# Graph-layer row projection: the per-head attention-term products shared between two engines, with separate completion semaphores

A Trainium2 kernel in raw Bass, reviewed for correctness before it was run.

## The reference

~~~python
import numpy as np
import jax
import jax.numpy as jnp
def _softmax(x, axis=-1):
    return jax.nn.softmax(x, axis=axis)
def _gelu(x):
    return jax.nn.gelu(x, approximate=True)
def _silu(x):
    return jax.nn.silu(x)
def _sigmoid(x):
    return jax.nn.sigmoid(x)
def _layernorm(x, axis=-1, eps=1e-5):
    m = jnp.mean(x, axis=axis, keepdims=True)
    v = jnp.var(x, axis=axis, keepdims=True)
    return (x - m) / jnp.sqrt(v + eps)
def _scatter_add(tgt, idx, src, axis=0):
    return tgt.at[idx].add(src)
def _segment_sum(src, seg, n):
    return jax.ops.segment_sum(src, seg, n)
kernel_name = 'mk_adj_preln_d2_adj_512_a20f2c'
def setup_inputs(seed: int = 0):
    np.random.seed(seed)
    _w = jnp.asarray
    def _rec_inputs():
        import jax
        import jax.numpy as jnp
        _gk = jax.random.key(seed)
        x = -0.0002928 + 1 * jax.random.normal(jax.random.fold_in(_gk, 1), (4096, 512), jnp.float32)
        _a = jax.random.bernoulli(jax.random.fold_in(_gk, 2), 0.00390625, (4096, 4096))
        _a = jnp.logical_or(_a, jnp.swapaxes(_a, -1, -2))
        _a = jnp.logical_or(_a, jnp.eye(4096, dtype=bool))
        _af = _a.astype(jnp.float32)
        _af = _af * jax.random.uniform(jax.random.fold_in(_gk, 3), (4096, 4096), jnp.float32, 0.05, 1)
        adj = _af
        return x, adj
    x, adj = _rec_inputs()
    def _L0_gnn_setup():
        import jax, jax.numpy as jnp
        import numpy as np
        N = 8192
        D = 512
        key = jax.random.key(seed)
        k_h, k_a, k_q, k_k, k_v = jax.random.split(key, 5)
        H = jax.random.normal(k_h, (N, D), dtype=jnp.float32)
        A = jax.random.uniform(k_a, (N, N), dtype=jnp.float32)
        W_Q = jax.random.uniform(k_q, (D, D), dtype=jnp.float32)
        W_K = jax.random.uniform(k_k, (D, D), dtype=jnp.float32)
        W_V = jax.random.uniform(k_v, (D, D), dtype=jnp.float32)
        return {'H': H, 'A': A, 'W_Q': W_Q, 'W_K': W_K, 'W_V': W_V}
    _L0_gnn_all = _L0_gnn_setup()
    _L0_gnn_in = {k: v for k, v in _L0_gnn_all.items() if k in ('W_Q', 'W_K', 'W_V', )}
    del _L0_gnn_all
    def _L1_gnn_setup():
        import jax, jax.numpy as jnp
        import numpy as np
        N, DIN, F, H = (4096, 512, 64, 8)
        EPS = float(np.finfo(np.float64).eps)
        key = jax.random.key(seed)
        ks = jax.random.split(key, 6)
        scale_k = (6.0 / (DIN + F)) ** 0.5
        scale_a = (6.0 / (F + 1)) ** 0.5
        return {'x': jax.random.normal(ks[0], (N, DIN), jnp.float32), 'adj': jax.random.normal(ks[1], (N, N), jnp.float32), 'kernels': jax.random.uniform(ks[2], (H, DIN, F), jnp.float32, -scale_k, scale_k), 'attn_self': jax.random.uniform(ks[3], (H, F), jnp.float32, -scale_a, scale_a), 'attn_neigh': jax.random.uniform(ks[4], (H, F), jnp.float32, -scale_a, scale_a), 'biases': jnp.zeros((H, F), jnp.float32)}
    _L1_gnn_all = _L1_gnn_setup()
    _L1_gnn_in = {k: v for k, v in _L1_gnn_all.items() if k in ('kernels', 'attn_self', 'attn_neigh', 'biases', )}
    del _L1_gnn_all
    return {
        "x": x,
        "adj": adj,
        "L0_gnn_W_Q": _L0_gnn_in["W_Q"],
        "L0_gnn_W_K": _L0_gnn_in["W_K"],
        "L0_gnn_W_V": _L0_gnn_in["W_V"],
        "L1_gnn_kernels": _L1_gnn_in["kernels"],
        "L1_gnn_attn_self": _L1_gnn_in["attn_self"],
        "L1_gnn_attn_neigh": _L1_gnn_in["attn_neigh"],
        "L1_gnn_biases": _L1_gnn_in["biases"],
    }
def reference(x, adj, L0_gnn_W_Q, L0_gnn_W_K, L0_gnn_W_V, L1_gnn_kernels, L1_gnn_attn_self, L1_gnn_attn_neigh, L1_gnn_biases):
    import jax
    import jax.numpy as jnp
    def _L0_gnn_ref(H, A, W_Q, W_K, W_V):
        import jax, jax.numpy as jnp
        import numpy as np
        N = 8192
        D = 512
        scale = 1.0 / jnp.sqrt(jnp.asarray(H.shape[1], dtype=H.dtype))
        HQ = H @ W_Q
        HK = H @ W_K
        scores = jnp.einsum('nd,md->nm', HQ, HK)
        scores = scores * A * scale
        attn = jax.nn.softmax(scores, axis=1)
        return attn @ (H @ W_V)
    def _L1_gnn_ref(x, adj, kernels, attn_self, attn_neigh, biases):
        import jax, jax.numpy as jnp
        import numpy as np
        N, DIN, F, H = (4096, 512, 64, 8)
        EPS = float(np.finfo(np.float64).eps)
        mask = (adj > 0).astype(x.dtype)
        outs = []
        for h in range(kernels.shape[0]):
            feats = x @ kernels[h]
            a_s = feats @ attn_self[h]
            a_n = feats @ attn_neigh[h]
            diff = a_s[:, None] - a_n[None, :]
            dense = jnp.exp(-(diff * diff)) * mask
            dense = dense / (dense.sum(axis=1, keepdims=True) + EPS)
            outs.append(dense @ feats + biases[h])
        out = jnp.concatenate(outs, axis=-1)
        return jax.nn.relu(out)
    h = jnp.maximum(_layernorm(x, axis=-1), 0.0)
    x = x + _L0_gnn_ref(h, adj, L0_gnn_W_Q, L0_gnn_W_K, L0_gnn_W_V)
    h = jnp.maximum(_layernorm(x, axis=-1), 0.0)
    x = x + _L1_gnn_ref(h, adj, L1_gnn_kernels, L1_gnn_attn_self, L1_gnn_attn_neigh, L1_gnn_biases)
    return x
_drawn_inputs = setup_inputs
def setup_inputs(seed=0):
    import zlib
    import numpy as np
    out = dict(_drawn_inputs(seed))
    spreads = {'L1_gnn_biases': (0.0, 0.8)}
    factors = {'L0_gnn_W_Q': 8.0,
     'L0_gnn_W_K': 7.871,
     'L1_gnn_kernels': 8.0,
     'L1_gnn_attn_self': 8.0,
     'L1_gnn_attn_neigh': 8.0}
    for name, (base, spread) in spreads.items():
        noise = np.random.default_rng([zlib.crc32(name.encode()), seed]).standard_normal(out[name].shape)
        drawn = base * np.exp(spread * noise) if base else spread * noise
        out[name] = jnp.asarray(drawn.astype(out[name].dtype))
    for name, factor in factors.items():
        out[name] = (out[name] * factor).astype(out[name].dtype)
    return out
~~~

## The kernel before

This version passed the check below.

Parts that the change does not touch are left out, as marked.

~~~python
from contextlib import ExitStack
import numpy as np
import concourse.bass as bass
from concourse import mybir
ALU = mybir.AluOpType
ACT = mybir.ActivationFunctionType
AX = mybir.AxisListType
F32 = mybir.dt.float32
F16 = mybir.dt.float16
P = 128
N, D = 4096, 512
HEADS, F = 8, 64
BLOCKS = N // P
DT = D // P
CHUNK = 512
CHUNKS = N // CHUNK
TPC = CHUNK // P
LN_EPS = 1e-5
SUM_EPS = float(np.finfo(np.float64).eps)
P_SCALE = 2.0 ** 15
G_TOP = 1024.0
LEAST = 1e-30
M_TOP = 1024.0
W_TOP = 64.0
GROUPS = 2
GH = HEADS // GROUPS
MC = 1024
FX = GH * F + GH
QUERY, GRAPH = "query", "graph"
class RowBlock:
    def __init__(self, pair, offset):
        self.number = 2 * pair + offset
        self.parity = offset % 2
        self.pair = pair + offset // 2
def ge(eng, sem, value):
    if isinstance(value, int) and value <= 0:
        return
    eng.wait_ge(sem, value)
# ... lines 39 to 50 left out
def open_allocator(nc, stack, prefix):
    def sb(name, shape, dt=F32):
        return stack.enter_context(nc.sbuf_tensor(prefix + name, shape, dt))
    def ps(name, shape=(P, CHUNK)):
        return stack.enter_context(nc.psum_tensor(prefix + name, list(shape), F32))
    def sem(name):
        return stack.enter_context(nc.semaphore(prefix + name))
    return sb, ps, sem
def make_identity(nc, ident):
    with nc.semaphore("ident_zeroed") as zeroed, nc.semaphore("ident_done") as done, nc.Block() as block:
# ... lines 61 to 67 left out
def prepare_weights(nc, ident, wqT, wkT, wv, wvT, m_parts, v_parts, m_unit, v_unit):
    with ExitStack() as stack:
        sb, ps, sem = open_allocator(nc, stack, "m_")
        wq_sb = sb("wq", [P, DT, D])
        wk_sb = sb("wk", [P, DT, D])
        wvT_sb = sb("wvT", [P, DT, D])
        wv_sb = sb("wv", [P, DT, D])
        m_sb = sb("m", [P, DT, D])
        m_top = sb("m_top", [P, 1])
        m_diagonal = sb("m_diagonal", [P, P])
        m_inverse = sb("m_inverse", [P, 1])
        top = sb("top", [P, DT])
        unit = sb("unit", [P, DT])
        diagonal = sb("diagonal", [P, DT, P])
        ones = sb("ones", [P, P])
        scale = sb("scale", [P, D])
        psM, psW, psTop = [ps("psM0"), ps("psM1")], ps("psW"), ps("psTop")
        m_step, m_spread, parts_step = sem("m_step"), sem("m_spread"), sem("parts_step")
        loaded, product, copied = sem("loaded"), sem("product"), sem("copied")
        wv_loaded, ones_ready = sem("wv_loaded"), sem("ones_ready")
        top_ready, unit_ready, diagonal_ready = sem("top_ready"), sem("unit_ready"), sem("diagonal_ready")
        spread, scale_ready, wv_scaled, v_unit_ready = sem("spread"), sem("scale_ready"), sem("wv_scaled"), sem("v_unit_ready")
        block = stack.enter_context(nc.Block())
        @block.sync
        def _(sp):
            sp.dma_start(wq_sb[:, :, :], wqT.rearrange("(t p) n -> p t n", p=P)).then_inc(loaded, 16)
            sp.dma_start(wk_sb[:, :, :], wkT.rearrange("(t p) n -> p t n", p=P)).then_inc(loaded, 16)
            sp.dma_start(wvT_sb[:, :, :], wvT.rearrange("(t p) n -> p t n", p=P)).then_inc(wv_loaded, 16)
            sp.dma_start(wv_sb[:, :, :], wv.rearrange("(t p) n -> p t n", p=P)).then_inc(wv_loaded, 16)
        @block.gpsimd
        def _(pool):
            pool.memset(ones[:, :], 1.0).then_inc(ones_ready, 1)
        @block.tensor
        def _(pe):
            pe.wait_ge(loaded, 32)
            for rows in range(DT):
                ge(pe, copied, rows - 1)
                for t in range(DT):
                    mm = pe.matmul(psM[rows % 2][:, :], wq_sb[:, t, rows * P:(rows + 1) * P], wk_sb[:, t, :],
                                   start=(t == 0), stop=(t == DT - 1))
                mm.then_inc(product, 1)
            pe.wait_ge(ones_ready, 1)
            pe.wait_ge(diagonal_ready, DT)
            for t in range(DT):
                mm = pe.matmul(psW[:, t * P:(t + 1) * P], ones[:, :], diagonal[:, t, :], start=True, stop=True)
            mm.then_inc(spread, 1)
            pe.wait_ge(m_step, 2)
            pe.matmul(psTop[:, 0:P], ones[:, :], m_diagonal[:, :], start=True, stop=True).then_inc(m_spread, 1)
        @block.scalar
        def _(act):
# ... lines 118 to 122 left out
        def _(dve):
            dve.wait_ge(wv_loaded, 32)
            dve.tensor_reduce(top[:, :], wvT_sb[:, :, :], AX.X, ALU.max, apply_absolute_value=True
                              ).then_inc(top_ready, 1)
            dve.wait_ge(top_ready, 1)
            dve.tensor_scalar(unit[:, :], top[:, :], LEAST, 1.0 / W_TOP, ALU.max, ALU.mult).then_inc(unit_ready, 1)
            dve.wait_ge(unit_ready, 1)
            for t in range(DT):
                dve.tensor_scalar(diagonal[:, t, :], ident[:, :], unit[:, t:t + 1], None, ALU.mult
                                  ).then_inc(diagonal_ready, 1)
            dve.wait_ge(spread, 1)
            dve.reciprocal(scale[:, :], psW[:, :]).then_inc(scale_ready, 1)
            dve.tensor_scalar(v_unit[:, :], psW[:, :], 1.0 / P_SCALE, None, ALU.mult).then_inc(v_unit_ready, 1)
            dve.wait_ge(scale_ready, 1)
            dve.tensor_tensor(wv_sb[:, :, :], wv_sb[:, :, :], scale[:, :].unsqueeze(1).broadcast_to([P, DT, D]),
                              ALU.mult).then_inc(wv_scaled, 1)
            dve.wait_ge(wv_scaled, 1)
            dve.tensor_copy(v_parts[:, 0, :, :], wv_sb[:, :, :]).then_inc(parts_step, 1)
            dve.wait_ge(parts_step, 1)
# ... lines 142 to 144 left out
            dve.tensor_reduce(m_top[:, :], m_sb[:, :, :].rearrange("p t n -> p (t n)"), AX.X, ALU.max,
                              apply_absolute_value=True).then_inc(m_step, 1)
            dve.wait_ge(m_step, 1)
            dve.tensor_scalar(m_diagonal[:, :], ident[:, :], m_top[:, :], None, ALU.mult).then_inc(m_step, 1)
            dve.wait_ge(m_spread, 1)
            dve.tensor_reduce(m_top[:, :], psTop[:, 0:P], AX.X, ALU.max, apply_absolute_value=True
                              ).then_inc(m_step, 1)
            dve.wait_ge(m_step, 3)
            dve.tensor_scalar(m_top[:, :], m_top[:, :], LEAST, 1.0 / M_TOP, ALU.max, ALU.mult).then_inc(m_step, 1)
            dve.wait_ge(m_step, 4)
            dve.tensor_scalar(m_unit[:, :], m_top[:, :], float(D) ** -0.5, None, ALU.mult).then_inc(m_step, 1)
            dve.reciprocal(m_inverse[:, :], m_top[:, :]).then_inc(m_step, 1)
            dve.wait_ge(m_step, 6)
            dve.tensor_scalar(m_parts[:, 0, :, :], m_sb[:, :, :], m_inverse[:, :], None, ALU.mult
                              ).then_inc(parts_step, 1)
            dve.wait_ge(parts_step, 3)
            dve.scalar_tensor_tensor(out=m_parts[:, 1, :, :], in0=m_sb[:, :, :], scalar=m_inverse[:, :],
                                     in1=m_parts[:, 0, :, :], op0=ALU.mult, op1=ALU.subtract
                                     ).then_inc(parts_step, 1)
            dve.wait_ge(v_unit_ready, 1)
            dve.wait_ge(parts_step, 4)
def project_rows(nc, kind, ident, rows, weights, res):
    query = kind == QUERY
    with ExitStack() as stack:
# ... lines 169 to 182 left out
        x_loaded = [sem("x_loaded0"), sem("x_loaded1")]
        w_loaded = sem("w_loaded")
        dve_stat = sem("dve_stat")
        var_ready, std_ready = sem("var_ready"), sem("std_ready")
# ... lines 187 to 191 left out
            gunit = sb("gunit", [P, 1])
            ginv = sb("ginv", [P, 1])
            gs = sb("gs", [P, D])
            gT = sb("gT", [P, 2, 2, D], F16)
            hT = sb("hT", [P, 2, 2, D], F16)
            hT_kept = sem("hT_kept")
            psG = ps("psG")
            psV = [ps("psV0"), ps("psV1")]
            v_ready, v_high, v_low = sem("v_ready"), sem("v_high"), sem("v_low")
            held_v = sem("held_v")
            g_step = sem("g_step")
            gs_ready, gT_ready = sem("gs_ready"), sem("gT_ready")
            gT_high, gT_low = sem("gT_high"), sem("gT_low")
            hT_high, hT_low = sem("hT_high"), sem("hT_low")
        else:
            hT = sb("hT", [P, 2, D])
            asn = sb("asn", [P, 2, D])
            fx = sb("fx", [P, 2, GROUPS, FX])
            s_all = sb("s_all", [P, HEADS, BLOCKS])
            sT = sb("sT", [P, 2, P])
            prod = sb("prod", [P, 2, D])
            feats_copied, prod_ready, s_ready = sem("feats_copied"), sem("prod_ready"), sem("s_ready")
            record_ready = sem("record_ready")
            sT_ready, sT_copied, s_stored = sem("sT_ready"), sem("sT_copied"), sem("s_stored")
        held, held_store = sem("held"), sem("held_store")
        block = stack.enter_context(nc.Block())
        x_rows = rows.rearrange("(b p) d -> b p d", p=P)
        @block.sync
        def _(sp):
            if not query:
                sp.dma_start(weights, res["w_dram"].rearrange("(t p) n -> p t n", p=P)).then_inc(w_loaded, 16)
                for i, name in enumerate(("attn_self", "attn_neigh")):
                    sp.dma_start(asn[:, i, :], res[name].partition_broadcast(P)).then_inc(w_loaded, 16)
            def step(at):
                b = at(0)
                ge(sp, h_ready, b.number - 1)
                sp.dma_start(xin[:, b.parity, :], x_rows[b.number]).then_inc(x_loaded[b.parity], 16)
            pipeline(sp, step, 0)
        @block.scalar
        def _(act):
            def step(at):
                b, a, z = at(0), at(1), at(2)
                if b:
                    act.wait_ge(var_ready, b.number + 1)
                    act.activation(std[:, :], var[:, :], ACT.Sqrt).then_inc(std_ready, 1)
                if a:
                    act.wait_ge(hT_ready, a.number + 1)
                    ge(act, v_ready if query else y_ready, a.number - 1)
                    if query:
                        ge(act, hT_kept, 2 * (a.number - 1))
                        act.activation(hT[:, a.parity, 0, :], psT[a.parity][:, :], ACT.Copy).then_inc(hT_high, 1)
                    else:
                        act.activation(hT[:, a.parity, :], psT[a.parity][:, :], ACT.Copy).then_inc(hT_copied, 1)
                if z and query:
                    act.wait_ge(v_ready, z.number + 1)
                    hold(act, held_v)
                    act.activation(res["v_hi"][:, z.number, :], psV[z.parity][:, :], ACT.Copy).then_inc(v_high, 1)
                if z and not query:
                    act.wait_ge(y_ready, z.number + 1)
                    ge(act, stored[z.parity], 16 * z.pair)
                    act.activation(fx[:, z.parity, :, 0:GH * F],
                                   psY[z.parity][:, :].rearrange("p (g f) -> p g f", g=GROUPS),
                                   ACT.Copy).then_inc(feats_copied, 1)
                if b:
                    act.wait_ge(norm_ready, b.number + 1)
                    ge(act, hT_ready, b.number - 1)
                    act.activation(h[:, b.parity, :], xin[:, b.parity, :], ACT.Relu,
                                   bias=shift[:, b.parity:b.parity + 1],
                                   scale=rstd[:, b.parity:b.parity + 1]).then_inc(h_ready, 1)
                if z and query:
                    act.wait_ge(gT_ready, z.number + 1)
                    ge(act, stored[z.parity], 16 * z.pair)
                    act.activation(gT[:, z.parity, 0, :], psG[:, :], ACT.Copy).then_inc(gT_high, 1)
            pipeline(act, step, 2)
# ... lines 266 to 273 left out
        def _(pe):
            ge(pe, w_loaded, 0 if query else 48)
            def product(ps, row, parts, ready):
                passes = ((0, 0), (0, 1), (1, 0))
                for i, (h_part, w_part) in enumerate(passes):
# ... lines 279 to 282 left out
                    for t in range(DT):
                        mm = pe.matmul(ps[row.parity][:, :], hT[:, row.parity, h_part, t * P:(t + 1) * P],
                                       parts[:, w_part, t, :], start=(i == 0 and t == 0),
                                       stop=(i == len(passes) - 1 and t == DT - 1))
                mm.then_inc(ready, 1)
            def step(at):
                a, z = at(1), at(2)
                if a:
                    pe.wait_ge(h_ready, a.number + 1)
                    ge(pe, hT_low if query else hT_copied, a.number - 1)
                    for t in range(DT):
                        mm = pe.transpose(psT[a.parity][:, t * P:(t + 1) * P], h[:, a.parity, t * P:(t + 1) * P],
                                          ident[:, :])
                    mm.then_inc(hT_ready, 1)
                if z and query:
                    ge(pe, v_low, z.number - 1)
                    product(psV, z, res["v_parts"], v_ready)
                    pe.wait_ge(gs_ready, z.number + 1)
                    ge(pe, gT_low, z.number)
                    for t in range(DT):
                        mm = pe.transpose(psG[:, t * P:(t + 1) * P], gs[:, t * P:(t + 1) * P], ident[:, :])
                    mm.then_inc(gT_ready, 1)
                if a and query:
                    ge(pe, gs_ready, a.number - 1)
                    product(psY, a, weights, y_ready)
                if a and not query:
                    pe.wait_ge(hT_copied, a.number + 1)
                    ge(pe, feats_copied, a.number - 1)
                    for t in range(DT):
                        mm = pe.matmul(psY[a.parity][:, :], hT[:, a.parity, t * P:(t + 1) * P], weights[:, t, :],
# ... lines 313 to 315 left out
            if not query:
                pe.wait_ge(s_ready, BLOCKS)
                pe.wait_ge(hT_copied, BLOCKS)
                s_cols = s_all[:, :, :].rearrange("p h b -> p (h b)")
                for half in range(2):
                    pe.transpose(psT[0][:, half * P:(half + 1) * P], s_cols[:, half * P:(half + 1) * P],
                                 ident[:, :]).then_inc(sT_ready, 1)
        @block.gpsimd
        def _(pool):
            def step(at):
                a, z = at(1), at(2)
                if a and query:
                    for part, (ready, kept) in enumerate(((hT_high, "hT_hi"), (hT_low, "hT_lo"))):
                        pool.wait_ge(ready, a.number + 1)
                        pool.tensor_copy(res[kept][:, :, a.number, :],
                                         hT[:, a.parity, part, :].rearrange("p (t q) -> p t q", t=DT)
                                         ).then_inc(hT_kept, 1)
                if z and query:
                    pool.wait_ge(gT_low, z.number + 1)
                    pool.wait_ge(gT_high, z.number + 1)
                    hold(pool, held_store)
                    pool.dma_start(res["g_dram"][z.number], gT[:, z.parity, :, :]).then_inc(stored[z.parity], 16)
                if z and not query:
                    pool.wait_ge(feats_copied, z.number + 1)
                    pool.wait_ge(record_ready, z.number + 1)
                    hold(pool, held_store)
                    pool.dma_start(res["fx_dram"][z.number], fx[:, z.parity, :, :]).then_inc(stored[z.parity], 16)
            pipeline(pool, step, 2)
            if query:
                pool.wait_ge(hT_kept, 2 * BLOCKS)
                pool.wait_ge(v_low, BLOCKS)
            for s in stored:
                pool.wait_ge(s, 16 * BLOCKS // 2)
        @block.vector
        def _(dve):
            SMALL = 6
            def variance(b):
                n = b.number
                dve.wait_ge(x_loaded[b.parity], 16 * (b.pair + 1))
                dve.bn_stats(stats[:, :], xin[:, b.parity, :]).then_inc(dve_stat, 1)
                dve.wait_ge(dve_stat, SMALL * n + 1)
                hold(dve, held)
                dve.bn_aggr(mv[:, :], stats[:, :]).then_inc(dve_stat, 1)
                dve.wait_ge(dve_stat, SMALL * n + 2)
                dve.tensor_scalar(var[:, :], mv[:, 1:2], LN_EPS, None, ALU.add).then_inc(var_ready, 1)
            def norm(b):
# ... lines 362 to 365 left out
                dve.scalar_tensor_tensor(out=vrr[:, :], in0=r0[:, :], scalar=var[:, :], in1=r0[:, :],
                                         op0=ALU.mult, op1=ALU.mult).then_inc(dve_stat, 1)
                dve.wait_ge(dve_stat, SMALL * n + 4)
                dve.tensor_scalar(corr[:, :], vrr[:, :], -0.5, 1.5, ALU.mult, ALU.add).then_inc(dve_stat, 1)
                dve.wait_ge(dve_stat, SMALL * n + 5)
                dve.tensor_tensor(rstd[:, b.parity:b.parity + 1], r0[:, :], corr[:, :], ALU.mult).then_inc(dve_stat, 1)
                dve.wait_ge(dve_stat, SMALL * n + 6)
                dve.scalar_tensor_tensor(out=shift[:, b.parity:b.parity + 1], in0=mv[:, 0:1], scalar=-1.0,
                                         in1=rstd[:, b.parity:b.parity + 1],
                                         op0=ALU.mult, op1=ALU.mult).then_inc(norm_ready, 1)
            def scale_g(z):
                n = z.number
                dve.wait_ge(y_ready, n + 1)
                ge(dve, gs_ready, n)
                dve.tensor_reduce(gtop[:, :], psY[z.parity][:, :], AX.X, ALU.max,
                                  apply_absolute_value=True).then_inc(g_step, 1)
                dve.wait_ge(g_step, 3 * n + 1)
                dve.tensor_scalar(gunit[:, :], gtop[:, :], LEAST, 1.0 / G_TOP, ALU.max, ALU.mult).then_inc(g_step, 1)
                dve.wait_ge(g_step, 3 * n + 2)
                dve.tensor_tensor(res["row_scale"][:, bass.ds(n, 1)], gunit[:, :], res["m_unit"][:, :], ALU.mult)\
                   .then_inc(res["row_scale_ready"], 1)
                dve.reciprocal(ginv[:, :], gunit[:, :]).then_inc(g_step, 1)
                dve.wait_ge(g_step, 3 * n + 3)
                ge(dve, gT_ready, n)
                dve.tensor_scalar(gs[:, :], psY[z.parity][:, :], ginv[:, :], None, ALU.mult).then_inc(gs_ready, 1)
            def split_hT(a):
                dve.wait_ge(hT_high, a.number + 1)
                dve.tensor_tensor(hT[:, a.parity, 1, :], psT[a.parity][:, :], hT[:, a.parity, 0, :],
                                  ALU.subtract).then_inc(hT_low, 1)
            def split_v(z):
                dve.wait_ge(v_high, z.number + 1)
                dve.tensor_tensor(res["v_lo"][:, z.number, :], psV[z.parity][:, :], res["v_hi"][:, z.number, :],
                                  ALU.subtract).then_inc(v_low, 1)
            def split_g(z):
                dve.wait_ge(gT_high, z.number + 1)
                dve.tensor_tensor(gT[:, z.parity, 1, :], psG[:, :], gT[:, z.parity, 0, :],
                                  ALU.subtract).then_inc(gT_low, 1)
            def attention_terms(z):
                n = z.number
                if isinstance(n, int) and n == 0:
                    dve.wait_ge(w_loaded, 48)
                dve.wait_ge(feats_copied, n + 1)
                ge(dve, s_ready, n)
                ge(dve, record_ready, n)
                for i in range(2):
                    dve.tensor_tensor(prod[:, i, :].rearrange("p (g f) -> p g f", g=GROUPS),
                                      fx[:, z.parity, :, 0:GH * F],
                                      asn[:, i, :].rearrange("p (g f) -> p g f", g=GROUPS),
                                      ALU.mult).then_inc(prod_ready, 1)
                dve.wait_ge(prod_ready, 2 * n + 1)
                dve.tensor_reduce(s_all[:, :, n], prod[:, 0, :].rearrange("p (h f) -> p h f", h=HEADS),
                                  AX.X, ALU.add).then_inc(s_ready, 1)
                dve.wait_ge(prod_ready, 2 * n + 2)
                dve.tensor_reduce(fx[:, z.parity, :, GH * F:FX],
                                  prod[:, 1, :].rearrange("p (g h f) -> p g h f", g=GROUPS, h=GH),
                                  AX.X, ALU.add, negate=True).then_inc(record_ready, 1)
            def step(at):
                b, a, z = at(0), at(1), at(2)
                if b:
                    variance(b)
                if z and query:
                    scale_g(z)
                if a and query:
                    split_hT(a)
                if b:
                    norm(b)
                if z and not query:
                    attention_terms(z)
                if z and query:
                    split_v(z)
                    split_g(z)
            pipeline(dve, step, 2)
def attend(nc, ident, res):
    with ExitStack() as stack:
# ... lines 440 to 458 left out
        g_loaded = [sem("g_loaded0"), sem("g_loaded1")]
        scale_ready = sem("scale_ready")
        scores_ready, scores_taken = sem("scores_ready"), sem("scores_taken")
        neg_ready, exp_ready = sem("neg_ready"), sem("exp_ready")
# ... lines 463 to 471 left out
        def _(sp):
            def step(at):
                b = at(0)
                ge(sp, scores_ready, CHUNKS * (b.number - 1))
                sp.dma_start(gT[:, b.parity, :, :], res["g_dram"][b.number]).then_inc(g_loaded[b.parity], 16)
                for q in range(CHUNKS // 2):
                    ge(sp, scores_taken, CHUNKS * (b.number - 1) + 2 * q + 2)
                    cols = slice(2 * q * CHUNK, (2 * q + 2) * CHUNK)
                    sp.dma_start(adj[:, cols], adj_rows[b.number, :, cols]).then_inc(adj_loaded[q], 16)
# ... lines 481 to 548 left out
        def _(dve):
            def step(at):
                b, a = at(0), at(1)
                if b:
                    ge(dve, scores_taken, CHUNKS * (b.number - 1))
                    dve.tensor_copy(row_scale[:, b.parity:b.parity + 1], res["row_scale"][:, bass.ds(b.number, 1)]
                                    ).then_inc(scale_ready, 1)
                    dve.wait_ge(scale_ready, b.number + 1)
                for c in range(CHUNKS):
                    cols = slice(c * CHUNK, (c + 1) * CHUNK)
# ... lines 559 to 573 left out
                if b:
                    dve.wait_ge(scores_taken, CHUNKS * (b.number + 1))
                    dve.tensor_reduce(neg_max[:, b.parity:b.parity + 1], maxes[:, :], AX.X, ALU.max,
                                      negate=True).then_inc(neg_ready, 1)
                if a:
                    dve.wait_ge(exp_ready, a.number + 1)
# ... lines 580 to 591 left out
def aggregate(nc, ident, res):
    KS = 8
    AS = 4
    MT = MC // P
    HALVES = MC // CHUNK
    PAIRS = GH // 2
    ACT_HEADS = 2
    VEC_HEADS = GH - ACT_HEADS
    LEAD = 2
    FAR = 1e19
    with ExitStack() as stack:
# ... lines 603 to 632 left out
        BANKS = (PAIRS + 1) * HALVES
        PARTS = GROUPS * (N // MC)
        TURNS = BLOCKS // KS
        PIECE = 2
        PIECES = MT // PIECE
        ADD_AT = KS - PIECES - 1
        LOAD_AT = 3
# ... lines 640 to 667 left out
        def _(sp):
# ... lines 669 to 679 left out
            def step(o, c, group, k, slot, u, g):
# ... lines 681 to 683 left out
                sp.wait_ge(w_used, g + 1)
                sp.dma_start(fx[:, slot, :], res["fx_dram"][k, :, group, :]).then_inc(fx_loaded[slot], 16)
            sweep(sp, step, first=first, late=load_x1)
            load_x1(PARTS - 1, N // MC - 1, 1)
        @block.scalar
        def _(act):
            def square(o, group, slot, u, g):
# ... lines 691 to 693 left out
                for a in range(ACT_HEADS):
                    act.activation(w[:, slot, a, :], s_rows[:, group, a, :], ACT.Square,
                                   bias=fx[:, slot, GH * F + a:GH * F + a + 1]).then_inc(squared, 1)
            def step(o, c, group, k, slot, u, g):
                ahead = (slot + 1) % KS, u + (slot + 1) // KS, g + 1
# ... lines 699 to 715 left out
        def _(pool):
# ... lines 717 to 720 left out
            pool.sem_inc(y_ready, 1)
            pool.memset(zeros[:, :], 0.0).then_inc(const_ready, 1)
            pool.memset(ones[:, :], 1.0).then_inc(const_ready, 1)
            def step(o, c, group, k, slot, u, g):
                pool.wait_ge(diff_ready, VEC_HEADS * (g + 1))
                half = w[:, slot, ACT_HEADS:GH, :]
                pool.tensor_tensor(half, half, half, ALU.mult).then_inc(pool_squared, 1)
            def add_bias(q, c, group, slot):
                if slot >= PIECES:
# ... lines 730 to 741 left out
        def _(dve):
            def differ(o, group, slot, u, g):
                dve.wait_ge(s_loaded, 16 * (o + 1))
                dve.wait_ge(adj_loaded[slot % AS], 16 * (KS // AS * u + slot // AS + 1))
                here = far[:, slot % AS, :]
                dve.tensor_scalar(here, here, 0.0, FAR, ALU.is_le, ALU.mult).then_inc(far_ready, 1)
                dve.wait_ge(fx_loaded[slot], 16 * (u + 1))
                dve.wait_ge(w_used, g + 1)
# ... lines 750 to 754 left out
            def mask(slot, g):
                dve.wait_ge(exped, g + 1)
                dve.scalar_tensor_tensor(out=w[:, slot, 0:ACT_HEADS, :],
                                         in0=far[:, slot % AS, :].unsqueeze(1).broadcast_to([P, ACT_HEADS, MC]),
                                         scalar=0.0, in1=w[:, slot, 0:ACT_HEADS, :],
                                         op0=ALU.is_equal, op1=ALU.mult).then_inc(masked, 1)
            def step(o, c, group, k, slot, u, g):
                ahead = (slot + LEAD) % KS, u + (slot + LEAD) // KS, g + LEAD
# ... lines 763 to 769 left out
            def copy_out(q):
                dve.wait_ge(w_used, KS + BLOCKS * (q + 1))
                dve.wait_ge(y_ready, 1 + PIECES * q)
                for i, banks in enumerate(psO + [psR]):
                    for half in range(HALVES):
                        dve.tensor_copy(outT[:, i, half * CHUNK:(half + 1) * CHUNK], banks[half][:, :]
                                        ).then_inc(outT_copied, 1)
            def add_eps(q, t):
                dve.wait_ge(nat_ready, MT * q + t + 1)
                sums = psN[t % 2][:, PAIRS * P:(PAIRS + 1) * P].rearrange("p (a r) -> p a r", a=GH)[:, :, 0]
                dve.tensor_scalar(recip[:, t, :], sums, SUM_EPS, None, ALU.add).then_inc(eps_added, 1)
            def invert(q, t):
                dve.wait_ge(eps_added, MT * q + t + 1)
                dve.reciprocal(recip[:, t, :], recip[:, t, :]).then_inc(recip_ready, 1)
            def divide(q, t):
                if t == 0:
                    dve.wait_ge(y_stored, 16 * (q + 1))
                dve.wait_ge(recip_ready, MT * q + t + 1)
                dve.tensor_tensor(y[:, t, :].rearrange("p (a f) -> p a f", a=GH),
                                  psN[t % 2][:, 0:PAIRS * P].rearrange("p (a f) -> p a f", a=GH),
                                  recip[:, t, :].unsqueeze(2).broadcast_to([P, GH, F]), ALU.mult
                                  ).then_inc(nat_taken, 1)
            def before_step(q, t):
# ... lines 793 to 813 left out
                dve.scalar_tensor_tensor(out=piece, in0=piece, scalar=0.0, in1=x1[:, PIECE * i:PIECE * (i + 1), :],
                                         op0=ALU.max, op1=ALU.add).then_inc(y_ready, 1)
            def first(o, c, group):
                if isinstance(o, int) and o == 0:
                    for slot in range(LEAD):
                        differ(o, group, slot, 0, slot)
            sweep(dve, step, turn_tile=before_step, tile=behind_step, first=first, late=finish)
            copy_out(PARTS - 1)
            for t in range(MT):
                add_eps(PARTS - 1, t)
                invert(PARTS - 1, t)
                divide(PARTS - 1, t)
            for i in range(PIECES):
                add_x1(PARTS - 1, N // MC - 1, 1, ADD_AT + i)
        @block.tensor
        def _(pe):
            pe.wait_ge(const_ready, 2)
            def first(o, c, group):
                ge(pe, outT_copied, BANKS * o)
                for bank in psO[0] + psO[1] + psR:
                    pe.matmul(bank[:, :].rearrange("p (i q) -> p i q", q=P), zeros[:, :],
                              zeros[:, :].unsqueeze(1).broadcast_to([P, CHUNK // P, P]), start=True, stop=False, skip_group_check=True)
            def step(o, c, group, k, slot, u, g):
                for pair in reversed(range(PAIRS)):
                    if pair:
                        pe.wait_ge(exped, g + 1)
                    else:
                        pe.wait_ge(masked, AS + g + 1)
                    for half in range(HALVES):
                        for i in range(2):
                            a = 2 * pair + i
                            pe.matmul(psO[pair][half][F * i:F * i + F, :], fx[:, slot, F * a:F * a + F],
                                      w[:, slot, a, half * CHUNK:(half + 1) * CHUNK],
                                      start=False, stop=False, skip_group_check=True)
                for half in range(HALVES):
                    for a in range(GH):
                        mm = pe.matmul(psR[half][32 * a:32 * a + 32, :], ones[:, :],
                                       w[:, slot, a, half * CHUNK:(half + 1) * CHUNK],
                                       start=False, stop=False, skip_group_check=True)
                mm.then_inc(w_used, 1)
            def turn_back(q, t):
                if t == 0:
                    pe.wait_ge(outT_copied, BANKS * (q + 1))
# ... lines 857 to 863 left out
def program(nc, x, adj, adjT, wqT, wkT, wv, wvT, wk1, attn_self, attn_neigh, biases, out):
    g_dram = nc.dram_tensor("g_dram", [BLOCKS, P, 2, D], F16).ap()
    x1_dram = nc.dram_tensor("x1_dram", [N, D], F32).ap()
    fx_dram = nc.dram_tensor("fx_dram", [BLOCKS, P, GROUPS, FX], F32).ap()
    s_dram = nc.dram_tensor("s_dram", [HEADS * BLOCKS, P], F32).ap()
    with nc.sbuf_tensor("ident", [P, P], F32) as ident:
        make_identity(nc, ident)
        with ExitStack() as stack:
            def resident(name, shape, dt):
                return stack.enter_context(nc.sbuf_tensor(name, shape, dt))
# ... lines 874 to 879 left out
            with nc.sbuf_tensor("m_parts", [P, 2, DT, D], F16) as m_parts, \
                    nc.sbuf_tensor("v_parts", [P, 2, DT, D], F16) as v_parts, \
                    nc.sbuf_tensor("score_unit", [P, 1], F32) as m_unit, nc.semaphore("row_scale_ready") as ready:
                prepare_weights(nc, ident, wqT, wkT, wv, wvT, m_parts, v_parts, m_unit, res["v_unit"])
                project_rows(nc, QUERY, ident, x, m_parts,
                             res | {"v_parts": v_parts, "m_unit": m_unit, "row_scale_ready": ready})
            attend(nc, ident, res)
        with nc.sbuf_tensor("wk1_sb", [P, DT, D], F32) as wk1_sb:
            project_rows(nc, GRAPH, ident, x1_dram, wk1_sb[:, :, :],
                         {"w_dram": wk1, "attn_self": attn_self, "attn_neigh": attn_neigh,
                          "fx_dram": fx_dram, "s_dram": s_dram})
        aggregate(nc, ident, {"adjT": adjT, "fx_dram": fx_dram, "s_dram": s_dram, "x1_dram": x1_dram,
                              "biases": biases, "out": out})
def kernel(x, adj, L0_gnn_W_Q, L0_gnn_W_K, L0_gnn_W_V, L1_gnn_kernels, L1_gnn_attn_self, L1_gnn_attn_neigh,
           L1_gnn_biases):
    import concourse.bacc as bacc
    from concourse.bass_utils import run_bass_kernel_spmd
    def laid(a):
        return np.ascontiguousarray(np.asarray(a))
    arrays = {
        "x": laid(x), "adj": laid(adj), "adjT": laid(np.asarray(adj).T),
        "wqT": laid(np.asarray(L0_gnn_W_Q).T), "wkT": laid(np.asarray(L0_gnn_W_K).T), "wv": laid(L0_gnn_W_V), "wvT": laid(np.asarray(L0_gnn_W_V).T),
        "wk1": laid(np.asarray(L1_gnn_kernels).transpose(1, 0, 2).reshape(D, HEADS * F)),
        "attn_self": laid(L1_gnn_attn_self).reshape(-1), "attn_neigh": laid(L1_gnn_attn_neigh).reshape(-1),
        "biases": laid(L1_gnn_biases).reshape(-1),
    }
    nc = bacc.Bacc("TRN2", target_bir_lowering=False, num_devices=1)
    args = [nc.dram_tensor(name, a.shape, F32, kind="ExternalInput").ap() for name, a in arrays.items()]
    out = nc.dram_tensor("out", (N, D), F32, kind="ExternalOutput").ap()
    program(nc, *args, out)
    result = run_bass_kernel_spmd(nc, [arrays], core_ids=[0])
    return result.results[0]["out"]
~~~

## The change

In the GRAPH pass of `project_rows`, each row block multiplies its features by `attn_self` and by `attn_neigh`, then sums each product per head. The change leaves the self product on the Vector engine and moves the neighbour product to GpSimd, which until now only issued the stores in this pass, so the two products can overlap. The shared `prod_ready` counter becomes `self_prod_ready` and `neigh_prod_ready`, each counting one increment per block. The remaining edits wrap long lines.

~~~diff
--- before.py
+++ after.py
@@ -85,9 +85,10 @@
         m_step, m_spread, parts_step = sem("m_step"), sem("m_spread"), sem("parts_step")
         loaded, product, copied = sem("loaded"), sem("product"), sem("copied")
         wv_loaded, ones_ready = sem("wv_loaded"), sem("ones_ready")
         top_ready, unit_ready, diagonal_ready = sem("top_ready"), sem("unit_ready"), sem("diagonal_ready")
-        spread, scale_ready, wv_scaled, v_unit_ready = sem("spread"), sem("scale_ready"), sem("wv_scaled"), sem("v_unit_ready")
+        spread, scale_ready = sem("spread"), sem("scale_ready")
+        wv_scaled, v_unit_ready = sem("wv_scaled"), sem("v_unit_ready")
         block = stack.enter_context(nc.Block())
         @block.sync
         def _(sp):
             sp.dma_start(wq_sb[:, :, :], wqT.rearrange("(t p) n -> p t n", p=P)).then_inc(loaded, 16)
@@ -209,10 +210,10 @@
             fx = sb("fx", [P, 2, GROUPS, FX])
             s_all = sb("s_all", [P, HEADS, BLOCKS])
             sT = sb("sT", [P, 2, P])
             prod = sb("prod", [P, 2, D])
-            feats_copied, prod_ready, s_ready = sem("feats_copied"), sem("prod_ready"), sem("s_ready")
-            record_ready = sem("record_ready")
+            self_prod_ready, neigh_prod_ready = sem("self_prod_ready"), sem("neigh_prod_ready")
+            feats_copied, s_ready, record_ready = sem("feats_copied"), sem("s_ready"), sem("record_ready")
             sT_ready, sT_copied, s_stored = sem("sT_ready"), sem("sT_copied"), sem("s_stored")
         held, held_store = sem("held"), sem("held_store")
         block = stack.enter_context(nc.Block())
         x_rows = rows.rearrange("(b p) d -> b p d", p=P)
@@ -335,10 +336,18 @@
                     pool.wait_ge(gT_high, z.number + 1)
                     hold(pool, held_store)
                     pool.dma_start(res["g_dram"][z.number], gT[:, z.parity, :, :]).then_inc(stored[z.parity], 16)
                 if z and not query:
-                    pool.wait_ge(feats_copied, z.number + 1)
-                    pool.wait_ge(record_ready, z.number + 1)
+                    n = z.number
+                    if isinstance(n, int) and n == 0:
+                        pool.wait_ge(w_loaded, 48)
+                    pool.wait_ge(feats_copied, n + 1)
+                    ge(pool, record_ready, n)
+                    pool.tensor_tensor(prod[:, 1, :].rearrange("p (g f) -> p g f", g=GROUPS),
+                                       fx[:, z.parity, :, 0:GH * F],
+                                       asn[:, 1, :].rearrange("p (g f) -> p g f", g=GROUPS),
+                                       ALU.mult).then_inc(neigh_prod_ready, 1)
+                    pool.wait_ge(record_ready, n + 1)
                     hold(pool, held_store)
                     pool.dma_start(res["fx_dram"][z.number], fx[:, z.parity, :, :]).then_inc(stored[z.parity], 16)
             pipeline(pool, step, 2)
             if query:
@@ -405,18 +414,15 @@
                 if isinstance(n, int) and n == 0:
                     dve.wait_ge(w_loaded, 48)
                 dve.wait_ge(feats_copied, n + 1)
                 ge(dve, s_ready, n)
-                ge(dve, record_ready, n)
-                for i in range(2):
-                    dve.tensor_tensor(prod[:, i, :].rearrange("p (g f) -> p g f", g=GROUPS),
-                                      fx[:, z.parity, :, 0:GH * F],
-                                      asn[:, i, :].rearrange("p (g f) -> p g f", g=GROUPS),
-                                      ALU.mult).then_inc(prod_ready, 1)
-                dve.wait_ge(prod_ready, 2 * n + 1)
+                dve.tensor_tensor(prod[:, 0, :].rearrange("p (g f) -> p g f", g=GROUPS),
+                                  fx[:, z.parity, :, 0:GH * F], asn[:, 0, :].rearrange("p (g f) -> p g f", g=GROUPS),
+                                  ALU.mult).then_inc(self_prod_ready, 1)
+                dve.wait_ge(self_prod_ready, n + 1)
                 dve.tensor_reduce(s_all[:, :, n], prod[:, 0, :].rearrange("p (h f) -> p h f", h=HEADS),
                                   AX.X, ALU.add).then_inc(s_ready, 1)
-                dve.wait_ge(prod_ready, 2 * n + 2)
+                dve.wait_ge(neigh_prod_ready, n + 1)
                 dve.tensor_reduce(fx[:, z.parity, :, GH * F:FX],
                                   prod[:, 1, :].rearrange("p (g h f) -> p g h f", g=GROUPS, h=GH),
                                   AX.X, ALU.add, negate=True).then_inc(record_ready, 1)
             def step(at):
@@ -831,9 +837,10 @@
             def first(o, c, group):
                 ge(pe, outT_copied, BANKS * o)
                 for bank in psO[0] + psO[1] + psR:
                     pe.matmul(bank[:, :].rearrange("p (i q) -> p i q", q=P), zeros[:, :],
-                              zeros[:, :].unsqueeze(1).broadcast_to([P, CHUNK // P, P]), start=True, stop=False, skip_group_check=True)
+                              zeros[:, :].unsqueeze(1).broadcast_to([P, CHUNK // P, P]), start=True, stop=False,
+                              skip_group_check=True)
             def step(o, c, group, k, slot, u, g):
                 for pair in reversed(range(PAIRS)):
                     if pair:
                         pe.wait_ge(exped, g + 1)
@@ -897,9 +904,10 @@
     def laid(a):
         return np.ascontiguousarray(np.asarray(a))
     arrays = {
         "x": laid(x), "adj": laid(adj), "adjT": laid(np.asarray(adj).T),
-        "wqT": laid(np.asarray(L0_gnn_W_Q).T), "wkT": laid(np.asarray(L0_gnn_W_K).T), "wv": laid(L0_gnn_W_V), "wvT": laid(np.asarray(L0_gnn_W_V).T),
+        "wqT": laid(np.asarray(L0_gnn_W_Q).T), "wkT": laid(np.asarray(L0_gnn_W_K).T),
+        "wv": laid(L0_gnn_W_V), "wvT": laid(np.asarray(L0_gnn_W_V).T),
         "wk1": laid(np.asarray(L1_gnn_kernels).transpose(1, 0, 2).reshape(D, HEADS * F)),
         "attn_self": laid(L1_gnn_attn_self).reshape(-1), "attn_neigh": laid(L1_gnn_attn_neigh).reshape(-1),
         "biases": laid(L1_gnn_biases).reshape(-1),
     }
~~~

## The check

The check is the build for the chip, then a run in the instruction-level simulator with its race detector on. The run must end, and the outputs must be finite and agree with the reference within bounds. The ways it can end:

A. it passes
B. a data race: two accesses to the same memory (SBUF, PSUM or DRAM) that nothing orders, a PSUM bank conflict among them
C. a semaphore race: a wait that different increments can meet, or an increment or clear that is not ordered with a wait and can change what the wait sees
D. deadlock or hang: instructions wait on each other for ever, whether the build finds the cycle, the simulator stops, or the run times out
E. NaN or inf turns up in an output or on the way
F. wrong values: finite, but they differ from the reference by more than the check allows
G. a read of memory that was never written or still holds another tile's data, or an access out of bounds
H. the build refuses the kernel: no space, an operand or instruction that the hardware rules do not allow, or a check of the builder such as low-precision accumulation
I. the chip stops the program with an error

## The review, before the run

The only behavioural edit is in the GRAPH branch of `project_rows`. The edits to `prepare_weights`, `aggregate` and `kernel` only rewrap lines.

**`prod[:, 1, :]`, new writer on Pool, reader on Vector.**
- Read after write: the record reduce is preceded by `dve.wait_ge(neigh_prod_ready, n + 1)`. Pool adds one per block, so block n's product brings the count to n+1.
- Write after read: Pool runs `ge(pool, record_ready, n)` before the product. Vector has then finished n record reduces, the last being block n-1, so the old product has been consumed.
- Pool's own write after write follows through the same chain.

**`prod[:, 0, :]`, Vector only.** `ge(dve, s_ready, n)` covers the overwrite after reduce n-1. `dve.wait_ge(self_prod_ready, n + 1)` covers the read. The old thresholds `2 * n + 1` and `2 * n + 2` correctly become `n + 1` on two counters.

**Dropped `ge(dve, record_ready, n)`.** It guarded Vector's overwrite of `prod[:, 1]`, which Vector no longer writes. The record tail of `fx` does not need it. ACT waits `stored[z.parity]` for `16 * z.pair` before writing features, and Vector waits `feats_copied` before writing the tail, so the previous store from that parity has ended.

**`fx[:, z.parity]`, new reader on Pool.**
- Pool waits `feats_copied, n + 1` before reading.
- ACT refills this parity at block n+2 only after the store of n. That store follows `pool.wait_ge(record_ready, n + 1)`, which follows the record reduce, which follows `neigh_prod_ready`. Pool's read has therefore ended.
- Vector's self read is closed by its own wait before the reduces.
- The tail columns interleave with the feature columns: columns 256..259 of each 260-wide group. Even under coarse address ranges, the tail write is ordered after both products.

**`asn`.** Three DMAs of 16 give 48, matching Pool's `wait_ge(w_loaded, 48)` at block 0. If that integer guard were not taken, PE's wait for 48 would still order the load through `y_ready` and `feats_copied`.

**Deadlock.** For block n, Pool needs `feats_copied` n+1 and `record_ready` n. It issues the product and only then waits for `record_ready` n+1. Vector needs that product to raise `record_ready` to n+1. At n=0 the first `record_ready` wait is skipped. ACT's `stored` wait depends on block n-2, whose store needs only earlier work. `norm(b)` comes before `attention_terms(z)` on Vector, and ACT produces `std_ready` and `feats_copied` before its `norm_ready` wait. There is no cycle.

**Semaphore counts.** Over 32 blocks `self_prod_ready`, `neigh_prod_ready`, `s_ready` and `record_ready` each reach 32. The last increment of each new counter is waited for by Vector. Each counter has one producing engine. `record_ready` cannot pass n while Pool waits for n, because the next increment needs Pool's product.

**Engine rules.** All three Pool operands are fp32 SBUF views of shape [128, 2, 256] starting at partition 0, with static parity. No PSUM is touched, which matters because the Trainium skill's PSUM page bars GpSimd from it. `aggregate` already uses `pool.tensor_tensor` with `ALU.mult`.

**Pool after Pool.** The skill's GPSIMD page warns that consecutive Pool instructions do not synchronise the cores. The following store reads `fx`, not `prod`, and it waits for Vector first.

**Ports.** A Vector instruction with two SBUF inputs contends for SBUF ports with a GpSimd instruction that reads SBUF. That costs time and does not change results.

**Numerics.** The product is the same fp32 multiply, reduced in the same order.

**Least trusted place.** Pool's sequence of product, `record_ready` wait, `hold(pool, held_store)` and dynamic-address store deserves least trust, because the bodies of `hold` and `pipeline` are not shown. The QUERY pass already mixes Pool compute, waits, `hold` and a store in the same form. A leftover use of `prod_ready` in an omitted line would stop the build. Every visible use was local to `attention_terms` and has been replaced.

Chances: A 93%, B 2%, C 1%, D 1%, E 0.3%, F 0.7%, G 0.5%, H 1.2%, I 0.3%.

Forecast: A

## The result

The version passed the check.

## Which parts matter

Each of these was run through the same check:

- the change without its part at lines 89 to 89 (from `spread, scale_ready, wv_scaled, v_unit_ready = sem("spread"), sem("sca`) of the kernel before: passed the check
- the change without its part at lines 339 to 340 (from `pool.wait_ge(feats_copied, z.number + 1)`) of the kernel before: deadlocked ("DeadlockException: Deadlock detected! / simulate(): machine quiescent with 8 timeline(s) still parked — deadlock: /   core 0 I-12005: parked on SemWait { wait: SyncWait { sync_type: semaphore, id: 174, ant_name: Some("g_h_ready"), wait_mode: sem_ge_reg, wait_value: None, wait_reg: Some("SP_tmp_3422") }, receive_overhead_ns: 0 }")

## Why

The version passed the check: the run ended, the race detector found nothing, and the values agreed. The risk was a direct two-way handshake between Pool and Vector within one block that did not exist before.

**The handshake.** In code order, Pool waits `feats_copied, n + 1`, issues the product that increments `neigh_prod_ready`, and only then reaches `pool.wait_ge(record_ready, n + 1)`. Vector reaches `dve.wait_ge(neigh_prod_ready, n + 1)` before the reduce that increments `record_ready`. Pool thus posts what Vector needs before it waits for Vector's answer, while Vector waits for the product first and posts after it.

The run without the part at lines 339 to 340 shows that Pool's increment is needed; it does not test the order. There Pool has no product, so nothing raises `neigh_prod_ready`.
- Vector, in `attention_terms` for block 0, stands at its wait for 1, ahead of the reduce.
- Pool stands at the wait for `record_ready` ahead of its store, so Pool waits for Vector.
- Vector waits for an increment that no instruction gives.

The message names `g_h_ready`, further down the chain. Vector issues no later `variance`, ACT therefore stops at `var_ready`, `h_ready` stops rising, and SP parks. The message shows a symptom, and its cause lies in the missing producer.

Placing Pool's `record_ready` wait for n+1 ahead of the product would close a real cycle (not run).

**`prod[:, 1, :]`.** Read after write is ordered by the `neigh_prod_ready` wait. Overwriting is ordered by `ge(pool, record_ready, n)`. Pool's previous trip has already waited for the same value before its store, since n-1+1 is n, so by reading the code that new line looks redundant. No run removed it alone.

**Two counters.** `self_prod_ready` has Vector as its only producer and `neigh_prod_ready` has Pool, one increment per block, with waits of n+1. Leaving `prod_ready` shared would have let Pool's increment meet Vector's wait for its own product. Keeping `2 * n + 1` on a one-per-block counter would ask for 3 at block 1 when only 2 can come (neither run).

**`fx`.** Pool is a new reader of the feature columns. ACT refills a parity only after `ge(act, stored[z.parity], 16 * z.pair)`. The store behind that count comes after `record_ready`, which comes after `neigh_prod_ready`, so Pool's read has ended. Vector's write of the tail `GH * F:FX` waits for both products. Dropping `ge(dve, record_ready, n)` was safe because Vector no longer writes `prod[:, 1, :]`.

**`asn`.** Three loads of 16 make 48, and Pool waits for 48 at block 0 if `n` is a Python integer there, which the omitted `pipeline` decides. PE's wait for 48 precedes every `feats_copied`, so a second path exists. Whether the detector would accept that path alone was not run.

**The rest.** The operands are fp32 in SBUF, so Pool touches no PSUM. The run without the part at line 89 passed, which fits a mere line split. The other wraps are the same by reading.

The evidence does not settle whether the move saves time, nor which of the new guards are needed singly.

## On a chip

The pass shows order and values, not speed: the skill's SBUF page says a Vector instruction with two SBUF inputs contends with GpSimd instructions that read SBUF, so the two products may block each other instead of overlapping. Nothing shown measures this kernel on a chip.

## The review in hindsight

The forecast of A was right. The deciding step was the deadlock paragraph: "It issues the product and only then waits for `record_ready` n+1. Vector needs that product". The run without the Pool part bears out that Vector needs the product, since without it the machine stops; the order was checked by reading.

The `fx` chain from store back to `neigh_prod_ready` and the change from `2 * n + 1` to `n + 1` were also worked out from lines and hold.

One point is incomplete. The review credits "Pool runs `ge(pool, record_ready, n)` before the product" with the overwrite order. It does not notice that Pool's previous trip already waited for the same count before its store, so that line probably adds nothing. This does not touch the verdict.

## What to carry to other kernels

When a step moves to another engine, check that the new engine posts its result before it waits for anything derived from that result. Give each producer its own counter where one producer's increment could meet a wait meant for another's, and recompute every threshold from increments per trip. If a run deadlocks, trace back from the parked semaphore: in the run without the Pool part the message named `g_h_ready`, while the missing increment was on `neigh_prod_ready`.
